# A change to a kernel

A Trainium2 kernel in raw Bass. Each change is traced through the code before it is run; then its result is given, and at the end why.

## The inputs

The reference program's inputs, by name, type and shape:

~~~text
x: float32 [6250, 256]
src: int32 [200000]
dst: int32 [200000]
edge_weight: float32 [200000]
L0_gnn_weight: float32 [256, 256]
L0_gnn_bias: float32 [256]
L0_mix_Wq: float32 [256, 256]
L0_mix_bq: float32 [256]
L0_mix_Wk: float32 [256, 256]
L0_mix_bk: float32 [256]
L0_mix_Wv: float32 [256, 256]
L0_mix_bv: float32 [256]
L0_mix_Wo: float32 [256, 256]
L0_mix_bo: float32 [256]
L0_mix_W1: float32 [256, 1024]
L0_mix_b1: float32 [1024]
L0_mix_W2: float32 [1024, 256]
L0_mix_b2: float32 [256]
L0_mix_ln1_g: float32 [256]
L0_mix_ln1_b: float32 [256]
L0_mix_ln2_g: float32 [256]
L0_mix_ln2_b: float32 [256]
L0_ffn_gamma: float32 [256]
L0_ffn_beta: float32 [256]
L0_ffn_Wr: float32 [256, 8]
L0_ffn_br: float32 [8]
L0_ffn_W1: float32 [8, 256, 512]
L0_ffn_b1: float32 [8, 512]
L0_ffn_W2: float32 [8, 512, 256]
L0_ffn_b2: float32 [8, 256]
~~~

## The kernel

This version passes the check below. Parts that the changes do not touch are left out, as marked.

~~~python
import concourse.bass as bass
# ... lines 2 to 7 stand in the diff
ACT = mybir.ActivationFunctionType
ds = bass.ds
P = 128
N = 6250
NE = 200000
D = 256
KC = D // P
# ... lines 15 to 18 left out
E = 8
H = 512
HC = H // P
EPS = 1e-5
NB = -(-N // P)
LASTN = N - (NB - 1) * P
GB = 4
FULL = NB // GB
# ... lines 27 to 44 left out
def wait(eng, sem, value, passed=None):
    eng.wait_ge(sem, value)
def wait_apart(eng, sem, value, passed):
    eng.wait_ge(sem, value)
    eng.sem_inc(passed, 1)
class Chain:
    def __init__(self, eng, sem, passed=None):
        self.eng, self.sem, self.base, self.off, self.k, self.passed = eng, sem, 0, 0, 0, passed
    def __call__(self, ins, apart=False):
        self.k += 1
        ins.then_inc(self.sem, 1)
        (wait_apart if apart else wait)(self.eng, self.sem, self.off + (self.base + self.k), self.passed)
    def turn(self, i, per):
        self.base, self.off, self.k = self.base + self.k, i * per, 0
    def end_turn(self, per):
        assert self.k == per, (self.k, per)
    def after(self, turns, per):
        self.base, self.off, self.k = self.base + turns * per, 0, 0
def over_groups(eng, chain, per, body):
    if chain is not None:
        chain.turn(0, 0)
    with eng.Fori(0, FULL) as g:
        if chain is not None:
            chain.off, chain.k = g * per, 0
        body(g, GB)
        if chain is not None:
            chain.end_turn(per)
# ... lines 72 to 81 stand in the diff
        def sem(name):
# ... lines 83 to 97 stand in the diff
        base = alloc(early, "base", [P, NB])
# ... lines 99 to 118 left out
        xn = mid[:, 0, :].rearrange("p (t d) -> p t d", t=GB)
# ... lines 120 to 124 left out
        wo_sb = alloc(early, "wo_sb", [P, KC, D])
# ... lines 126 to 132 stand in the diff
        kneg = alloc(early, "kneg", [P, 2, D])
        kphi = alloc(early, "kphi", [P, 2, D])
        vaug = alloc(early, "vaug", [P, 2, KC, P + 4])
        sup_sb = alloc(early, "sup_sb", [P, GB, D])
# ... lines 137 to 153 left out
        h1 = alloc(early, "h1", [P, GB, D])
        tmp = alloc(early, "tmp", [P, GB, D])
# ... lines 156 to 185 stand in the diff
        x_in = sem("x_in")
# ... lines 187 to 219 left out
        sup_read = sem("sup_read")
        sup_stored = sem("sup_stored")
        kvacc_done = sem("kvacc_done")
        kvbd_done = sem("kvbd_done")
        xn2_done = sem("xn2_done")
# ... lines 225 to 241 left out
        var2_done = sem("var2_done")
        std2_done = sem("std2_done")
        mix_done = sem("mix_done")
        tab_in = [sem(f"tab_in{h}") for h in range(2)]
        gathered = [sem(f"gathered{h}") for h in range(2)]
        hot_done = [sem(f"hot_done{h}") for h in range(2)]
# ... lines 248 to 282 stand in the diff
            split = (P - 1) * EC
# ... lines 284 to 288 left out
            sp.dma_start(R[:, 0:NB - 1, :], x[0:(NB - 1) * P, :].rearrange("(t p) d -> p t d", p=P)).then_inc(x_in, 16)
            sp.dma_start(R[0:LASTN, NB - 1, :], x[(NB - 1) * P:N, :]).then_inc(x_in, 16)
# ... lines 291 to 297 stand in the diff
            with nc.allow_non_contiguous_dma(reason="bias columns, a few kilobytes"):
# ... lines 299 to 301 left out
            def stage(it, h):
                col = it * (2 * SH) + h * SH
                sp.dma_start(st_rec[h][:, :, :], rec[:, ds(col, SH), :]).then_inc(staged[h], 16)
                sp.dma_start(st_pos[h][:, :], pos_i[:, ds(col, SH)]).then_inc(staged[h], 16)
# ... lines 306 to 314 left out
            def load_slots(it, h):
                sp.dma_start(st_tab[h][:, :, :], table[:, ds(it * (2 * HT) + h * HT, HT), :]).then_inc(tab_in[h], 16)
# ... lines 317 to 324 left out
            for h in range(2):
# ... lines 326 to 360 stand in the diff
            seq(pool.memset(ones[:, :], 1.0))
            seq(pool.iota(iota_row[:, :], [[1, P]], base=0, channel_multiplier=0, allow_small_or_imprecise_dtypes=True))
            seq(pool.iota(iota_g[:, :], [[1, NG]], base=0, channel_multiplier=0, allow_small_or_imprecise_dtypes=True))
            seq(pool.affine_select(out=ident[:, :], in_=ones[:, :], compare_op=ALU.is_equal, fill=0.0, base=0,
# ... lines 365 to 382 left out
            pool.wait_ge(sup_stored, 16 * (FULL + 1))
# ... lines 384 to 390 left out
            pool.wait_ge(mix_done, FULL + 1)
# ... lines 392 to 398 left out
        def _(pe):
# ... lines 400 to 411 left out
            def transposes(nb, source, banks, done):
                for c in range(KC):
                    for j in range(nb):
                        last = pe.transpose(ps[banks[c]][:, j * P:(j + 1) * P], source[:, j, c * P:(c + 1) * P], ident[:, :])
                last.then_inc(done, 1)
            pe.wait_ge(mixw_in, 16 * MIXW_DMAS)
# ... lines 418 to 449 left out
            def pass2(g, nb):
                T = nb * P
                pe.wait_ge(xn2_done, g + 1)
# ... lines 453 to 501 left out
            with pe.Fori(1, GATHER_STEPS) as it:
# ... lines 503 to 555 stand in the diff
            act.wait_ge(z_ready, 1)
# ... lines 557 to 560 left out
            act.activation(rstd[:, :], mv[:, :, 1], ACT.Sqrt, bias=eps_col[:, 0:1]).then_inc(std_done, 1)
            def copy_transposed(g, nb, wait, to, done):
                T = nb * P
                act.wait_ge(wait, g + 1)
                act.activation(to[:, 0, 0:T], ps[0][:, 0:T], ACT.Copy)
                act.activation(to[:, 1, 0:T], ps[1][:, 0:T], ACT.Copy).then_inc(done, 1)
            def pass1(g, nb):
                copy_transposed(g, nb, tr_done, xnT, trc_done)
                for j in range(nb):
                    n = g * GB + (j + 1)
                    act.wait_ge(kneg_done, n)
                    act.activation(kneg[:, j % 2, :], kneg[:, j % 2, :], ACT.Exp).then_inc(kexp_done, 1)
                    act.wait_ge(sup_done, n)
                    act.activation(sup_sb[:, j, :], ps[4 + j % 2 * 2][:, 0:D], ACT.Copy).then_inc(sup_read, 1)
                act.wait_ge(sup_read, g * GB + nb)
                act.dma_start(support[ds(g * (GB * P), nb * P), :].rearrange("(t p) d -> p t d", p=P),
                              sup_sb[:, 0:nb, :]).then_inc(sup_stored, 16)
                act.wait_ge(sup_stored, g * 16 + 16)
            over_groups(act, None, 0, pass1)
# ... lines 580 to 585 stand in the diff
                act.wait_ge(var1_done, g + 1)
                act.activation(grs[:, 0:nb], gmv[:, 0:nb, 1], ACT.Sqrt, bias=eps_col[:, 0:1]).then_inc(std1_done, 1)
                copy_transposed(g, nb, trh_done, hT, trhc_done)
                for f in range(FC):
# ... lines 590 to 596 stand in the diff
                for c in range(CARRY):
# ... lines 598 to 628 stand in the diff
            ebi, eai, eci = eb[:, :].bitcast(I32), ea[:, :].bitcast(I32), ec[:, :].bitcast(I32)
            seq(dve.memset(ebi[:, TAILE:EC], N))
            seq(dve.memset(eai[:, TAILE:EC], 0))
            dve.memset(ec[:, TAILE:EC], 0.0).then_inc(e_ready, 1)
            dve.memset(R[:, NB - 1, :], 0.0).then_inc(r_ready, 1)
# ... lines 634 to 652 left out
            dve.sem_inc(counts_done, 1)
# ... lines 654 to 659 left out
            dve.sem_inc(gb_done, 1)
# ... lines 661 to 673 left out
            dve.sem_inc(flags_done, 1)
# ... lines 675 to 690 left out
            dve.tensor_tensor(out=pos_i[:, 0:EC], in0=eci, in1=eb[:, :], op=ALU.add).then_inc(pos_done, 1)
# ... lines 692 to 696 left out
            dve.tensor_tensor(out=dest_i[:, :], in0=dest_f[:, :], in1=iota_g[:, :], op=ALU.add).then_inc(dest_done, 1)
# ... lines 698 to 709 left out
            dve.sem_inc(var_done, 1)
            dve.wait_ge(std_done, 1)
            seq(dve.reciprocal(out=rstd[:, :], in_=rstd[:, :]))
            def normalise(g, nb, to, source, dynamic):
                for j in range(nb):
                    n = g * GB + j
                    s = source[:, ds(n, 1), :].rearrange("p a d -> p (a d)") if dynamic else source[:, j, :]
                    last = dve.tensor_scalar(out=to[:, j, :], in0=s, scalar1=mv[:, ds(n, 1), 0:1].rearrange("p a d -> p (a d)"),
                                             scalar2=rstd[:, ds(n, 1)], op0=ALU.subtract, op1=ALU.mult)
                return last
            dve.wait_ge(mixw_in, 16 * MIXW_DMAS)
            def pass1(g, nb):
                normalise(g, nb, xn, R, True).then_inc(xn_done, 1)
                for j in range(nb):
# ... lines 724 to 731 left out
                    dve.tensor_tensor(out=vaug[:, j % 2, :, 0:P], in0=bank[:, D:2 * D].rearrange("p (c e) -> p c e", c=KC),
                                      in1=bkv_b[:, D:2 * D].rearrange("p (c e) -> p c e", c=KC), op=ALU.add).then_inc(kv_read, 1)
                    dve.wait_ge(kexp_done, n)
                    dve.scalar_tensor_tensor(out=kphi[:, j % 2, :], in0=kraw[:, j % 2, :], scalar=0.0, in1=kneg[:, j % 2, :],
                                             op0=ALU.max, op1=ALU.add).then_inc(kphi_done, 1)
# ... lines 737 to 745 left out
            def wide(row, nb):
                return row_b[:, row:row + 1, :].to_broadcast([P, nb, D])
            def layer_norm(nb, t, affine, to, var_ready, std_ready, g, s=stats, m=gmv, r=grs):
                for j in range(nb):
                    last = dve.bn_stats(out=s[:, j, :], in_=t[:, j, :])
                seq(last, apart=True)
                for j in range(nb):
                    last = dve.bn_aggr(out=m[:, j, :], in_=s[:, j, :])
                last.then_inc(var_ready, 1)
                dve.wait_ge(std_ready, g + 1)
                seq(dve.reciprocal(out=r[:, 0:nb], in_=r[:, 0:nb]))
                for j in range(nb):
                    if affine is None:
                        last = dve.tensor_scalar(out=to(j), in0=t[:, j, :], scalar1=m[:, j, 0:1], scalar2=r[:, j:j + 1],
                                                 op0=ALU.subtract, op1=ALU.mult)
                    else:
                        last = dve.scalar_tensor_tensor(out=t[:, j, :], in0=t[:, j, :], scalar=m[:, j, 0:1], in1=affine[0],
                                                        op0=ALU.subtract, op1=ALU.mult)
                if affine is not None:
                    seq(last)
                    for j in range(nb):
                        last = dve.scalar_tensor_tensor(out=to(j), in0=t[:, j, :], scalar=r[:, j:j + 1], in1=affine[1],
                                                        op0=ALU.mult, op1=ALU.add)
                return last
# ... lines 770 to 775 stand in the diff
                                      op0=ALU.add, op1=ALU.min).then_inc(qneg_done, 1)
                    last = dve.tensor_scalar(out=qphi[:, hh, 0:T], in0=ps[2 + hh][:, 0:T], scalar1=bq_col[:, hh:hh + 1], scalar2=0.0,
                                             op0=ALU.add, op1=ALU.max)
# ... lines 779 to 800 left out
                layer_norm(nb, tmp, (row_b[:, 2, :], row_b[:, 3, :]), lambda j: h1[:, j, :], var1_done, std1_done, g).then_inc(h1_done, 1)
                dve.wait_ge(trh_done, g + 1)
                dve.wait_ge(h1_done, g + 1)
                seq(dve.tensor_tensor(out=h1[:, 0:nb, :], in0=h1[:, 0:nb, :], in1=wide(1, nb), op=ALU.add))
                dve.wait_ge(ff2_done, g + 1)
                for q in range(-(-nb // 2)):
                    w = min(2, nb - 2 * q)
# ... lines 808 to 816 stand in the diff
                dve.wait_ge(tab_in[h], it * 16 + 16)
                if wait_free:
                    dve.wait_ge(summed[h], it * HALF_G)
                for k in range(HT):
                    last = dve.tensor_scalar(out=hot[h][:, k, :], in0=iota_row[:, :], scalar1=st_tab[h][:, k, 1:2],
                                             scalar2=st_tab[h][:, k, 2:3], op0=ALU.is_equal, op1=ALU.mult)
                last.then_inc(hot_done[h], 1)
            def carry_on(it, h, wait_stored):
                for q in range(HALF_G):
# ... lines 826 to 829 left out
                    dve.scalar_tensor_tensor(out=carry[:, c, :], in0=carry[:, (c - 1) % CARRY, :],
                                             scalar=keep[:, ds(it * CARRY + c, 1)], in1=ps[c][:, 0:D],
                                             op0=ALU.mult, op1=ALU.add).then_inc(carried, 1)
# ... lines 833 to 841 left out
            step(1, False, True)
# ... lines 843 to 904 stand in the diff
          "L0_mix_b2", "L0_mix_ln1_g", "L0_mix_ln1_b", "L0_mix_ln2_g", "L0_mix_ln2_b", "L0_ffn_gamma", "L0_ffn_beta",
# ... lines 906 to 920 left out
~~~

## The check

Each version is built for the chip and then run in the instruction-level simulator with its race detector on. The run must end, and the outputs must be finite and agree with the reference within bounds. A version can fail by a data race, a semaphore race, a deadlock, NaN or inf, wrong values, a read of memory that it has not written, or a refusal by the build. The simulator fills memory that was never written with NaN and refuses most reads of bytes that still belong to an earlier tile.

## Change 1, to the kernel above

~~~diff
--- before.py
+++ after.py
@@ -2,6 +2,7 @@
 from concourse import mybir
 from contextlib import ExitStack
 F32 = mybir.dt.float32
+F32R = mybir.dt.float32r
 I32 = mybir.dt.int32
 U32 = mybir.dt.uint32
 ALU = mybir.AluOpType
@@ -72,10 +73,31 @@
     if chain is not None:
         chain.after(FULL, per)
     body(FULL, 1)
+LO_CREDIT, GELU_CREDIT, DOWN_CREDIT, READ_CREDIT = 2, 1, 2 * GB, GB
+PREPARE_SEQ = 4 + 2 + 3 + 4 + 4
+def over_pairs(eng, chain, per, body):
+    assert FULL % 2 == 0
+    if chain is not None:
+        chain.turn(0, 0)
+    with eng.Fori(0, FULL // 2 - 1) as i:
+        if chain is not None:
+            chain.off, chain.k = i * per, 0
+        over_pairs.turn = i
+        for k in range(2):
+            body(i * 2 + k, k, GB, GB)
+        if chain is not None:
+            chain.end_turn(per)
+    if chain is not None:
+        chain.after(FULL // 2 - 1, per)
+    body(FULL - 2, 0, GB, GB)
+    body(FULL - 1, 1, GB, 1)
+    body(FULL, 0, 1, 0)
 def program(nc, x, src, dst, edge_weight, gnn_w, gnn_b, Wq, bq, Wk, bk, Wv, bv, Wo, bo,
             W1, b1, W2, b2, ln1_g, ln1_b, ln2_g, ln2_b, gamma, beta, Wr, br, eW1, eb1, eW2, eb2, out):
     support = nc.dram_tensor("support", (NB * P, D), F32).ap()
     slots = nc.dram_tensor("slots", (P * NT + (ECP - EC) * P, 4), F32).ap()
+    xnb = nc.dram_tensor("xnb", (NB * P, D), F32).ap()
+    resid = nc.dram_tensor("resid", (NB * P, D), F32).ap()
     agg = nc.dram_tensor("agg", ((NB + NG) * P, D), F32).ap()
     ctx = ExitStack()
     with ctx:
@@ -83,15 +105,15 @@
             return ctx.enter_context(nc.semaphore(name))
         def alloc(stack, name, shape, dt=F32):
             return stack.enter_context(nc.sbuf_tensor(name, shape, dt))
-        R = alloc(ctx, "R", [P, NB, D])
         ident = alloc(ctx, "ident", [P, P])
         iota_row = alloc(ctx, "iota_row", [P, P])
         ones = alloc(ctx, "ones", [P, P])
         eps_col = alloc(ctx, "eps_col", [P, 1])
-        mv = alloc(ctx, "mv", [P, NB, 2])
-        rstd = alloc(ctx, "rstd", [P, NB])
         ps = [ctx.enter_context(nc.psum_tensor(f"ps{i}", [P, 512], F32)) for i in range(8)]
         early = ExitStack()
+        R = alloc(early, "R", [P, NB, D])
+        mv = alloc(early, "mv", [P, NB, 2])
+        rstd = alloc(early, "rstd", [P, NB])
         rec = alloc(early, "rec", [P, ECP, 4])
         pos_i = alloc(early, "pos_i", [P, ECP], I32)
         cnt = alloc(early, "cnt", [P, NB])
@@ -126,7 +148,7 @@
         w1_sb = alloc(early, "w1_sb", [P, KC, FF])
         w2_sb = alloc(early, "w2_sb", [P, FC, D])
         bkv_b = alloc(early, "bkv_b", [P, 2 * D])
-        row_b = alloc(early, "row_b", [P, 6, D])
+        row_b = alloc(early, "row_b", [P, 7, D])
         bq_col = alloc(early, "bq_col", [P, KC])
         b1_col = alloc(early, "b1_col", [P, FC])
         kraw = alloc(early, "kraw", [P, 2, D])
@@ -156,30 +178,31 @@
         hT = alloc(early, "hT", [P, KC, GB * P])
         early.close()
         late = ExitStack()
-        zT = alloc(late, "zT", [P, NB, KC, P])
-        ew1_sb = alloc(late, "ew1_sb", [P, E, KC, H])
-        ew2_sb = alloc(late, "ew2_sb", [P, E, HC, D])
+        up_w = [alloc(late, f"up_w{k}", [P, E, KC, H], F32R) for k in range(2)]
+        down_w = [alloc(late, f"down_w{k}", [P, E, HC, D], F32R) for k in range(2)]
+        hid = alloc(late, "hid", [P, 2, GB * P])
+        hid_s = [alloc(late, f"hid_s{k}", [P, 2, HC, GB * P], F32R) for k in range(2)]
+        z_s = [alloc(late, f"z_s{k}", [P, 2, KC, GB * P], F32R) for k in range(2)]
+        work = alloc(late, "work", [P, 4, GB * D])
+        y = [work[:, k, :].rearrange("p (t d) -> p t d", d=D) for k in range(2)]
+        ag = work[:, 2, :].rearrange("p (t d) -> p t d", d=D)
+        xb = work[:, 3, :].rearrange("p (t d) -> p t d", d=D)
+        router_f = alloc(late, "router_f", [P, KC, E])
+        router_w = [alloc(late, f"router_w{k}", [P, KC, E], F32R) for k in range(2)]
         eb1_col = alloc(late, "eb1_col", [P, E * HC])
         eb2_sb = alloc(late, "eb2_sb", [E, D])
-        wr_sb = alloc(late, "wr_sb", [P, KC, E])
         br_b = alloc(late, "br_b", [P, E])
-        lrow_b = alloc(late, "lrow_b", [P, 3, D])
-        wfg = alloc(late, "wfg", [P, GB, E])
-        hid = alloc(late, "hid", [P, 2, HC, GB * P])
-        xg = hid[:, 0, 0:2, :].rearrange("p a (t d) -> p (a t) d", d=D)
-        ag = hid[:, 0, 2:4, :].rearrange("p a (t d) -> p (a t) d", d=D)
-        zg = hid[:, 1, 0:2, :].rearrange("p a (t d) -> p (a t) d", d=D)
-        zTg = hid[:, 1, 2:4, :].rearrange("p a (t d) -> p (a t) d", d=KC * P).rearrange("p t (c q) -> p t c q", c=KC)
+        lrow_b = alloc(late, "lrow_b", [P, 2, D])
         lstats = alloc(late, "lstats", [P, GB, 6])
         lmv = alloc(late, "lmv", [P, GB, 2])
         lrs = alloc(late, "lrs", [P, GB])
         logit = alloc(late, "logit", [P, GB, E])
         top = alloc(late, "top", [P, GB, 8])
         topi = alloc(late, "topi", [P, GB, 8], U32)
-        topf = alloc(late, "topf", [P, NB, 2])
-        gw = alloc(late, "gw", [P, NB, 4])
-        wfull = alloc(late, "wfull", [P, NB, E])
-        wtmp = alloc(late, "wtmp", [P, NB, E])
+        topf = alloc(late, "topf", [P, GB, 2])
+        gw = alloc(late, "gw", [P, GB, 4])
+        wfull = [alloc(late, f"wfull{k}", [P, GB, E]) for k in range(2)]
+        wtmp = alloc(late, "wtmp", [P, GB, E])
         wfT = alloc(late, "wfT", [E, GB * P])
         late.close()
         edges_in = sem("edges_in")
@@ -248,35 +271,37 @@
         summed = [sem(f"summed{h}") for h in range(2)]
         carried = sem("carried")
         agg_stored = [sem(f"agg_stored{c}") for c in range(CARRY)]
+        xnb_ready = sem("xnb_ready")
+        xnb_stored = sem("xnb_stored")
+        resid_stored = sem("resid_stored")
         late_in = sem("late_in")
-        ew_in = sem("ew_in")
-        rg_in = sem("rg_in")
-        rx_done = sem("rx_done")
-        varA_done = sem("varA_done")
-        stdA_done = sem("stdA_done")
-        varB_done = sem("varB_done")
-        stdB_done = sem("stdB_done")
+        stage_in = [sem(f"stage_in{k}") for k in range(2)]
+        whi_done = sem("whi_done")
+        wlo_done = sem("wlo_done")
+        group_in = [sem(f"group_in{k}") for k in range(2)]
+        var_t = sem("var_t")
+        std_t = sem("std_t")
         z_done = sem("z_done")
-        trz_done = sem("trz_done")
-        trzc_done = sem("trzc_done")
+        zt_done = sem("zt_done")
+        zhi_done = sem("zhi_done")
+        zlo_done = sem("zlo_done")
         logit_done = sem("logit_done")
-        logit_read = sem("logit_read")
         gap_done = sem("gap_done")
-        gexp_done = sem("gexp_done")
+        exp_done = sem("exp_done")
         wfull_done = sem("wfull_done")
-        wfg_done = sem("wfg_done")
         wft_done = sem("wft_done")
         wftc_done = sem("wftc_done")
         bias_done = sem("bias_done")
         bias_read = sem("bias_read")
         up_done = sem("up_done")
         gelu_done = sem("gelu_done")
+        hi_done = sem("hi_done")
+        lo_done = sem("lo_done")
         down_done = sem("down_done")
         down_read = sem("down_read")
-        y_done = sem("y_done")
-        out_stored = sem("out_stored")
-        MIXW_DMAS = 17
-        LATE_DMAS = 7
+        out_stored = [sem(f"out_stored{k}") for k in range(2)]
+        MIXW_DMAS = 18
+        LATE_DMAS = 6
         block = ctx.enter_context(nc.Block())
         @block.sync
         def _(sp):
@@ -291,7 +316,7 @@
             for w, a in ((wg_sb[:, :, :], gnn_w), (wkv_sb[:, :, 0:D], Wk), (wkv_sb[:, :, D:2 * D], Wv),
                          (wq_sb[:, :, :], Wq), (wo_sb[:, :, :], Wo), (w1_sb[:, :, :], W1), (w2_sb[:, :, :], W2)):
                 sp.dma_start(w, a.rearrange("(c p) n -> p c n", p=P)).then_inc(mixw_in, 16)
-            for n, a in enumerate((bo, b2, ln1_g, ln1_b, ln2_g, ln2_b)):
+            for n, a in enumerate((bo, b2, ln1_g, ln1_b, ln2_g, ln2_b, gnn_b)):
                 sp.dma_start(row_b[:, n, :], a.partition_broadcast(P)).then_inc(mixw_in, 16)
             sp.dma_start(bkv_b[:, 0:D], bk.partition_broadcast(P)).then_inc(mixw_in, 16)
             sp.dma_start(bkv_b[:, D:2 * D], bv.partition_broadcast(P)).then_inc(mixw_in, 16)
@@ -326,35 +351,54 @@
                 sp.wait_ge(gathered[h], GATHER_STEPS * 16 * HT)
             for c in range(CARRY):
                 sp.wait_ge(agg_stored[c], NG // CARRY * 16)
-            for n, a in enumerate((gnn_b, gamma, beta)):
+            sp.wait_ge(resid_stored, 16 * (FULL + 1))
+            sp.wait_ge(xnb_stored, 16 * (FULL + 1))
+            for n, a in enumerate((gamma, beta)):
                 sp.dma_start(lrow_b[:, n, :], a.partition_broadcast(P)).then_inc(late_in, 16)
             sp.dma_start(br_b[:, :], br.partition_broadcast(P)).then_inc(late_in, 16)
             sp.dma_start(eb2_sb[:, :], eb2).then_inc(late_in, 16)
-            sp.dma_start(wr_sb[:, :, :], Wr.rearrange("(c p) n -> p c n", p=P)).then_inc(late_in, 16)
+            sp.dma_start(router_f[:, :, :], Wr.rearrange("(c p) n -> p c n", p=P)).then_inc(late_in, 16)
             with nc.allow_non_contiguous_dma(reason="bias columns, a few kilobytes"):
                 sp.dma_start(eb1_col[:, :], eb1.rearrange("e (c p) -> p (e c)", p=P)).then_inc(late_in, 16)
-            def load_group(g, nb):
-                row = g * (GB * P)
+            for e in range(E):
+                if e >= 2:
+                    sp.wait_ge(wlo_done, 2 * (e - 1) + 1)
+                sp.dma_start(work[:, 2 * (e % 2), :].rearrange("p (c n) -> p c n", c=KC),
+                             eW1[e, :, :].rearrange("(c p) n -> p c n", p=P)).then_inc(stage_in[e % 2], 16)
+                sp.dma_start(work[:, 2 * (e % 2) + 1, :].rearrange("p (c n) -> p c n", c=HC),
+                             eW2[e, :, :].rearrange("(c p) n -> p c n", p=P)).then_inc(stage_in[e % 2], 16)
+            sp.wait_ge(wlo_done, 2 * E + 1)
+            def store_group(g, k, nb):
+                sp.wait_ge(down_read, g * (E * GB) + (E * nb + READ_CREDIT))
                 if nb == GB:
-                    sp.dma_start(xg[:, :, :], x[ds(row, GB * P), :].rearrange("(t p) d -> p t d", p=P)).then_inc(rg_in, 16)
+                    sp.dma_start(out[ds(g * (GB * P), GB * P), :].rearrange("(t p) d -> p t d", p=P),
+                                 y[k]).then_inc(out_stored[k], 16)
                 else:
-                    sp.dma_start(xg[0:LASTN, 0, :], x[row:N, :]).then_inc(rg_in, 16)
-                sp.dma_start(ag[:, 0:nb, :], agg[ds(row, nb * P), :].rearrange("(t p) d -> p t d", p=P)).then_inc(rg_in, 16)
-            load_group(0, GB)
-            sp.dma_start(ew1_sb[:, :, :, :], eW1.rearrange("e (c p) n -> p e c n", p=P)).then_inc(ew_in, 16)
-            sp.dma_start(ew2_sb[:, :, :, :], eW2.rearrange("e (c p) n -> p e c n", p=P)).then_inc(ew_in, 16)
-            with sp.Fori(1, FULL) as g:
-                sp.wait_ge(rx_done, g)
-                load_group(g, GB)
-            sp.wait_ge(rx_done, FULL)
-            load_group(FULL, 1)
-            with sp.Fori(0, FULL) as g:
-                sp.wait_ge(y_done, g + 1)
-                sp.dma_start(out[ds(g * (GB * P), GB * P), :].rearrange("(t p) d -> p t d", p=P),
-                             R[:, ds(g * GB, GB), :]).then_inc(out_stored, 16)
-            sp.wait_ge(y_done, FULL + 1)
-            sp.dma_start(out[FULL * GB * P:N, :], R[0:LASTN, NB - 1, :]).then_inc(out_stored, 16)
-            sp.wait_ge(out_stored, 16 * (FULL + 1))
+                    sp.dma_start(out[g * (GB * P):N, :], y[k][0:LASTN, 0, :]).then_inc(out_stored[k], 16)
+            def load_group(n, k, nb, before):
+                row = n * (GB * P)
+                if before:
+                    sp.wait_ge(zt_done, n * KC)
+                for to, a in ((ag, agg), (xb, xnb)):
+                    sp.dma_start(to[:, 0:nb, :], a[ds(row, nb * P), :].rearrange("(t p) d -> p t d", p=P)).then_inc(group_in[k], 16)
+                if before == 2:
+                    sp.wait_ge(out_stored[k], (n // 2 if isinstance(n, int) else before_pairs[0]) * 16)
+                sp.dma_start(y[k][:, 0:nb, :], resid[ds(row, nb * P), :].rearrange("(t p) d -> p t d", p=P)).then_inc(group_in[k], 16)
+            before_pairs = [0]
+            load_group(0, 0, GB, 0)
+            load_group(1, 1, GB, 1)
+            store_group(0, 0, GB)
+            with sp.Fori(1, FULL // 2) as i:
+                before_pairs[0] = i
+                load_group(i * 2, 0, GB, 2)
+                store_group(i * 2 - 1, 1, GB)
+                load_group(i * 2 + 1, 1, GB, 2)
+                store_group(i * 2, 0, GB)
+            load_group(FULL, 0, 1, 2)
+            store_group(FULL - 1, 1, GB)
+            store_group(FULL, 0, 1)
+            sp.wait_ge(out_stored[0], 16 * (FULL // 2 + 1))
+            sp.wait_ge(out_stored[1], 16 * (FULL // 2))
         @block.gpsimd
         def _(pool):
             seq = Chain(pool, pool_seq)
@@ -503,53 +547,80 @@
                 for h in range(2):
                     sum_half(it, h, True)
             pe.wait_ge(late_in, 16 * LATE_DMAS)
-            def route(g, nb):
-                pe.wait_ge(z_done, g + 1)
-                transposes(nb, zg, (2, 3), trz_done)
-                pe.wait_ge(trzc_done, g + 1)
+            def split_product(to, a, b, first=True, last=True):
+                for n, (s, m) in enumerate(((0, 0), (0, 1), (1, 0))):
+                    ins = pe.matmul(to, lhsT=a(s), rhs=b(m), start=(first and n == 0), stop=(last and n == 2))
+                return ins
+            def prepare(slot, n, k, nb):
+                if slot in (2, 3):
+                    c = slot - 2
+                    pe.wait_ge(z_done, n + 1)
+                    if c:
+                        pe.wait_ge(zlo_done, n * KC + 1)
+                    for j in range(nb):
+                        last = pe.transpose(ps[3][:, j * P:(j + 1) * P], ag[:, j, c * P:(c + 1) * P], ident[:, :])
+                    last.then_inc(zt_done, 1)
+                if slot == 4:
+                    pe.wait_ge(zlo_done, n * KC + KC)
+                    pe.wait_ge(wlo_done, 2 * E + 1)
+                    for j in range(nb):
+                        for c in range(KC):
+                            last = split_product(ps[3][:, j * E:(j + 1) * E], lambda s: z_s[s][:, k, c, j * P:(j + 1) * P],
+                                                 lambda m: router_w[m][:, c, :], c == 0, c == KC - 1)
+                    last.then_inc(logit_done, 1)
+                if slot == 6:
+                    pe.wait_ge(wfull_done, n + 1)
+                    for j in range(nb):
+                        last = pe.transpose(ps[3][0:E, j * P:(j + 1) * P], wfull[k][:, j, :], ident[:, :])
+                    last.then_inc(wft_done, 1)
+                if slot in (7, 8):
+                    h = slot - 7
+                    if h == 0:
+                        pe.wait_ge(wftc_done, n + 1)
+                    else:
+                        pe.wait_ge(bias_read, n * 2 + 1)
+                    for j in range(2 * h, min(nb, 2 * h + 2)):
+                        last = pe.matmul(ps[3][:, (j % 2) * D:(j % 2 + 1) * D], lhsT=wfT[:, j * P:(j + 1) * P],
+                                         rhs=eb2_sb[:, :], start=True, stop=True)
+                    if nb > 2 * h:
+                        last.then_inc(bias_done, 1)
+            def up(g, e, k, nb):
+                T = nb * P
+                for f in range(HC):
+                    c = e * HC + f
+                    if f == 0:
+                        pe.wait_ge(gelu_done, g * (E * HC) + (c + GELU_CREDIT))
+                    if f == 3:
+                        pe.wait_ge(gelu_done, g * (E * HC) + (c - 2 + GELU_CREDIT))
+                    for kc in range(KC):
+                        last = split_product(ps[f % 3][:, 0:T], lambda s: up_w[s][:, e, kc, f * P:(f + 1) * P],
+                                             lambda m: z_s[m][:, k, kc, 0:T], kc == 0, kc == KC - 1)
+                    last.then_inc(up_done, 1)
+            def down(g, e, nb):
+                pe.wait_ge(lo_done, g * (E * HC) + (e * HC + HC + LO_CREDIT))
                 for j in range(nb):
-                    for c in range(KC):
-                        last = pe.matmul(ps[4][:, j * E:(j + 1) * E], lhsT=zTg[:, j, c, :], rhs=wr_sb[:, c, :],
-                                         start=(c == 0), stop=(c == KC - 1))
-                last.then_inc(logit_done, 1)
-            over_groups(pe, None, 0, route)
-            pe.wait_ge(wfull_done, 1)
-            pe.wait_ge(ew_in, 32)
-            def experts(g, nb):
-                T = nb * P
-                pe.wait_ge(wfg_done, g + 1)
-                for j in range(nb):
-                    last = pe.transpose(ps[0][0:E, j * P:(j + 1) * P], wfg[:, j, :], ident[:, :])
-                last.then_inc(wft_done, 1)
-                pe.wait_ge(wftc_done, g + 1)
-                for j in range(nb):
-                    last = pe.matmul(ps[4 + j][:, 0:D], lhsT=wfT[:, j * P:(j + 1) * P], rhs=eb2_sb[:, :], start=True, stop=True)
-                last.then_inc(bias_done, 1)
-                def up(e):
+                    read = (e - 1) * nb + j + 1 if e else j + 1 - GB
+                    pe.wait_ge(down_read, g * (E * GB) + (read + READ_CREDIT))
                     for f in range(HC):
-                        if e:
-                            pe.wait_ge(gelu_done, g * (E * HC) + ((e - 1) * HC + f + 1))
-                        for c in range(KC):
-                            last = pe.matmul(ps[f][:, 0:T], lhsT=ew1_sb[:, e, c, f * P:(f + 1) * P],
-                                             rhs=zT[:, ds(g * GB, nb), c, :], start=(c == 0), stop=(c == KC - 1))
-                        last.then_inc(up_done, 1)
-                def down(e):
-                    pe.wait_ge(gelu_done, g * (E * HC) + (e + 1) * HC)
-                    for j in range(nb):
-                        if e == 0:
-                            pe.wait_ge(bias_read, g * GB + (j + 1))
-                        else:
-                            pe.wait_ge(down_read, g * (E * GB) + ((e - 1) * nb + j + 1))
-                        for f in range(HC):
-                            last = pe.matmul(ps[4 + j][:, 0:D], lhsT=hid[:, e % 2, f, j * P:(j + 1) * P],
-                                             rhs=ew2_sb[:, e, f, :], start=(f == 0), stop=(f == HC - 1))
-                        last.then_inc(down_done, 1)
-                up(0)
+                        last = split_product(ps[4 + j][:, 0:D], lambda s: hid_s[s][:, e % 2, f, j * P:(j + 1) * P],
+                                             lambda m: down_w[m][:, e, f, :], f == 0, f == HC - 1)
+                    last.then_inc(down_done, 1)
+            def group(g, k, nb, nb_next):
                 for e in range(E):
                     if e + 1 < E:
-                        up(e + 1)
-                    down(e)
-            over_groups(pe, None, 0, experts)
+                        up(g, e + 1, k, nb)
+                    elif nb_next:
+                        up(g + 1, 0, 1 - k, nb_next)
+                    down(g, e, nb)
+                    if e == 0:
+                        prepare(8, g, k, nb)
+                    if nb_next:
+                        prepare(e, g + 1, 1 - k, nb_next)
+            for slot in range(8):
+                prepare(slot, 0, 0, GB)
+            pe.wait_ge(wlo_done, 2 * E + 1)
+            up(0, 0, 0, GB)
+            over_pairs(pe, None, 0, group)
         @block.scalar
         def _(act):
             seq = Chain(act, act_seq)
@@ -580,6 +651,8 @@
             def pass2(g, nb):
                 T = nb * P
                 copy_transposed(g, nb, tr2_done, xnT, trc2_done)
+                act.wait_ge(xnb_ready, g + 1)
+                act.dma_start(xnb[ds(g * (GB * P), T), :].rearrange("(t p) d -> p t d", p=P), sup_sb[:, 0:nb, :]).then_inc(xnb_stored, 16)
                 for hh in range(KC):
                     act.wait_ge(qneg_done, g * KC + (hh + 1))
                     act.activation(qneg[:, hh, 0:T], qneg[:, hh, 0:T], ACT.Exp).then_inc(qexp_done, 1)
@@ -590,7 +663,11 @@
                     act.wait_ge(ff1_done, g * FC + (f + 1))
                     act.activation(uT[:, f, 0:T], ps[4 + f % 2][:, 0:T], ACT.Relu, bias=b1_col[:, f:f + 1]).then_inc(relu_done, 1)
                 act.wait_ge(var2_done, g + 1)
+                act.wait_ge(xnb_stored, g * 16 + 16)
                 act.activation(grs[:, 0:nb], gmv[:, 0:nb, 1], ACT.Sqrt, bias=eps_col[:, 0:1]).then_inc(std2_done, 1)
+                act.wait_ge(mix_done, g + 1)
+                act.dma_start(resid[ds(g * (GB * P), T), :].rearrange("(t p) d -> p t d", p=P), h1[:, 0:nb, :]).then_inc(resid_stored, 16)
+                act.wait_ge(resid_stored, g * 16 + 16)
             over_groups(act, None, 0, pass2)
             act.wait_ge(dest_done, 1)
             with act.Fori(0, GATHER_STEPS) as it:
@@ -598,31 +675,53 @@
                     where = act.value_load(dest_i[0:1, ds(it * CARRY + c, 1)], min_val=0, max_val=NB + NG - 1)
                     act.wait_ge(carried, it * CARRY + (c + 1))
                     act.dma_start(agg[ds(where * P, P), :], carry[:, c, :]).then_inc(agg_stored[c], 16)
-            def route(g, nb):
-                act.wait_ge(varA_done, g + 1)
-                act.activation(lrs[:, 0:nb], lmv[:, 0:nb, 1], ACT.Sqrt, bias=eps_col[:, 0:1]).then_inc(stdA_done, 1)
-                act.wait_ge(varB_done, g + 1)
-                act.activation(lrs[:, 0:nb], lmv[:, 0:nb, 1], ACT.Sqrt, bias=eps_col[:, 0:1]).then_inc(stdB_done, 1)
-                act.wait_ge(trz_done, g + 1)
-                for c in range(KC):
-                    ins = act.activation(zT[:, ds(g * GB, nb), c, :], ps[2 + c][:, 0:nb * P].rearrange("p (t q) -> p t q", q=P), ACT.Copy)
-                    last = act.activation(zTg[:, 0:nb, c, :], ps[2 + c][:, 0:nb * P].rearrange("p (t q) -> p t q", q=P), ACT.Copy)
-                last.then_inc(trzc_done, 1)
-            over_groups(act, None, 0, route)
-            act.wait_ge(gap_done, 1)
-            act.activation(gw[:, :, 1], gw[:, :, 0], ACT.Exp).then_inc(gexp_done, 1)
-            def experts(g, nb):
+            act.wait_ge(late_in, 16 * LATE_DMAS)
+            act.activation(router_w[0][:, :, :], router_f[:, :, :], ACT.Copy).then_inc(whi_done, 1)
+            for e in range(E):
+                act.wait_ge(stage_in[e % 2], 32 * (e // 2 + 1))
+                for n, w in enumerate((up_w, down_w)):
+                    act.activation(w[0][:, e, :, :].rearrange("p c n -> p (c n)"), work[:, 2 * (e % 2) + n, :],
+                                   ACT.Copy).then_inc(whi_done, 1)
+            def prepare(slot, n, k, nb):
                 T = nb * P
-                act.wait_ge(wft_done, g + 1)
-                act.activation(wfT[:, 0:T], ps[0][0:E, 0:T], ACT.Copy).then_inc(wftc_done, 1)
+                if slot == 0:
+                    act.wait_ge(var_t, n + 1)
+                    act.activation(lrs[:, 0:nb], lrs[:, 0:nb], ACT.Sqrt).then_inc(std_t, 1)
+                if slot in (2, 3):
+                    c = slot - 2
+                    act.wait_ge(zt_done, n * KC + (c + 1))
+                    act.activation(z_s[0][:, k, c, 0:T], ps[3][:, 0:T], ACT.Copy).then_inc(zhi_done, 1)
+                if slot == 5:
+                    act.wait_ge(gap_done, n + 1)
+                    act.activation(gw[:, 0:nb, 1], gw[:, 0:nb, 0], ACT.Exp).then_inc(exp_done, 1)
+                if slot == 6:
+                    act.wait_ge(wft_done, n + 1)
+                    act.activation(wfT[:, 0:T], ps[3][0:E, 0:T], ACT.Copy).then_inc(wftc_done, 1)
+            def hidden(g, e, nb):
+                T = nb * P
+                for f in range(HC):
+                    n = e * HC + f + 1
+                    act.wait_ge(up_done, g * (E * HC) + n)
+                    act.wait_ge(lo_done, g * (E * HC) + (n - 2 + LO_CREDIT))
+                    act.activation(hid[:, f % 2, 0:T], ps[f % 3][:, 0:T], ACT.Gelu,
+                                   bias=eb1_col[:, e * HC + f:e * HC + f + 1]).then_inc(gelu_done, 1)
+                    if f == 0:
+                        used = (e - 1) * nb if e >= 2 else (e - 1) * GB
+                        act.wait_ge(down_done, g * (E * GB) + (used + DOWN_CREDIT))
+                    act.wait_ge(gelu_done, g * (E * HC) + (n + GELU_CREDIT))
+                    act.activation(hid_s[0][:, e % 2, f, 0:T], hid[:, f % 2, 0:T], ACT.Copy).then_inc(hi_done, 1)
+            def group(g, k, nb, nb_next):
                 for e in range(E):
-                    for f in range(HC):
-                        act.wait_ge(up_done, g * (E * HC) + (e * HC + f + 1))
-                        if f == 0 and e >= 2:
-                            act.wait_ge(down_done, g * (E * GB) + (e - 1) * nb)
-                        act.activation(hid[:, e % 2, f, 0:T], ps[f][:, 0:T], ACT.Gelu,
-                                       bias=eb1_col[:, e * HC + f:e * HC + f + 1]).then_inc(gelu_done, 1)
-            over_groups(act, None, 0, experts)
+                    if e + 1 < E:
+                        hidden(g, e + 1, nb)
+                    elif nb_next:
+                        hidden(g + 1, 0, nb_next)
+                    if nb_next:
+                        prepare(e, g + 1, 1 - k, nb_next)
+            for slot in range(8):
+                prepare(slot, 0, 0, GB)
+            hidden(0, 0, GB)
+            over_pairs(act, None, 0, group)
         @block.vector
         def _(dve):
             seq = Chain(dve, dve_seq, dve_passed)
@@ -770,6 +869,8 @@
             def pass2(g, nb):
                 T = nb * P
                 normalise(g, nb, xn, R, True).then_inc(xn2_done, 1)
+                dve.wait_ge(xn2_done, g + 1)
+                dve.tensor_tensor(out=sup_sb[:, 0:nb, :], in0=xn[:, 0:nb, :], in1=wide(6, nb), op=ALU.add).then_inc(xnb_ready, 1)
                 dve.wait_ge(q_done, g + 1)
                 for hh in range(KC):
                     dve.tensor_scalar(out=qneg[:, hh, 0:T], in0=ps[2 + hh][:, 0:T], scalar1=bq_col[:, hh:hh + 1], scalar2=0.0,
@@ -808,9 +909,10 @@
                     last = dve.tensor_tensor(out=tmp[:, 2 * q:2 * q + w, :], in0=h1[:, 2 * q:2 * q + w, :],
                                              in1=ps[6 + q][:, 0:w * D].rearrange("p (t d) -> p t d", d=D), op=ALU.add)
                 seq(last)
-                layer_norm(nb, tmp, (row_b[:, 4, :], row_b[:, 5, :]),
-                           lambda j: R[:, ds(g * GB + j, 1), :].rearrange("p a d -> p (a d)"), var2_done, std2_done, g).then_inc(mix_done, 1)
-            PASS2_SEQ = 13
+                seq(layer_norm(nb, tmp, (row_b[:, 4, :], row_b[:, 5, :]), lambda j: tmp[:, j, :], var2_done, std2_done, g))
+                dve.tensor_tensor(out=h1[:, 0:nb, :], in0=tmp[:, 0:nb, :], in1=R[:, ds(g * GB, nb), :], op=ALU.add).then_inc(mix_done, 1)
+            PASS2_SEQ = 14
+            dve.wait_ge(sup_stored, 16 * (FULL + 1))
             over_groups(dve, seq, PASS2_SEQ, pass2)
             dve.wait_ge(mix_done, FULL + 1)
             def select(it, h, wait_free):
@@ -843,62 +945,113 @@
             with dve.Fori(2, GATHER_STEPS) as it:
                 step(it, True, True)
             carry_on(GATHER_STEPS - 1, 1, True)
-            dve.wait_ge(late_in, 16 * LATE_DMAS)
-            def route(g, nb):
-                dve.wait_ge(rg_in, g * 32 + 32)
-                seq(normalise(g, nb, zg, xg, False))
-                seq(dve.tensor_tensor(out=ag[:, 0:nb, :], in0=ag[:, 0:nb, :], in1=zg[:, 0:nb, :], op=ALU.add))
-                seq(dve.tensor_tensor(out=ag[:, 0:nb, :], in0=ag[:, 0:nb, :], in1=lrow_b[:, 0:1, :].to_broadcast([P, nb, D]), op=ALU.add))
-                seq(dve.scalar_tensor_tensor(out=ag[:, 0:nb, :], in0=ag[:, 0:nb, :], scalar=0.0, in1=xg[:, 0:nb, :],
-                                             op0=ALU.max, op1=ALU.add))
-                seq(dve.tensor_tensor(out=R[:, ds(g * GB, nb), :], in0=R[:, ds(g * GB, nb), :], in1=ag[:, 0:nb, :], op=ALU.add))
-                dve.sem_inc(rx_done, 1)
-                seq(dve.tensor_copy(out=zg[:, 0:nb, :], in_=R[:, ds(g * GB, nb), :]))
-                seq(layer_norm(nb, zg, None, lambda j: zg[:, j, :], varA_done, stdA_done, g, lstats, lmv, lrs))
-                layer_norm(nb, zg, (lrow_b[:, 1, :], lrow_b[:, 2, :]), lambda j: zg[:, j, :], varB_done, stdB_done, g,
-                           lstats, lmv, lrs).then_inc(z_done, 1)
-                dve.wait_ge(logit_done, g + 1)
-                seq(dve.tensor_tensor(out=logit[:, 0:nb, :], in0=ps[4][:, 0:nb * E].rearrange("p (t e) -> p t e", e=E),
-                                      in1=br_b[:, None, :].to_broadcast([P, nb, E]), op=ALU.add), apart=True)
+            dve.sem_inc(lo_done, LO_CREDIT)
+            dve.sem_inc(gelu_done, GELU_CREDIT)
+            dve.sem_inc(down_done, DOWN_CREDIT)
+            dve.sem_inc(down_read, READ_CREDIT)
+            dve.wait_ge(whi_done, 1)
+            dve.tensor_tensor(out=router_w[1][:, :, :], in0=router_f[:, :, :], in1=router_w[0][:, :, :].bitcast(F32),
+                              op=ALU.subtract).then_inc(wlo_done, 1)
+            for e in range(E):
+                for n, w in enumerate((up_w, down_w)):
+                    dve.wait_ge(whi_done, 2 * e + n + 2)
+                    dve.tensor_tensor(out=w[1][:, e, :, :].rearrange("p c n -> p (c n)"), in0=work[:, 2 * (e % 2) + n, :],
+                                      in1=w[0][:, e, :, :].rearrange("p c n -> p (c n)").bitcast(F32),
+                                      op=ALU.subtract).then_inc(wlo_done, 1)
+            def prepare(slot, n, k, nb, pair):
+                T = nb * P
+                if slot == 0:
+                    dve.wait_ge(group_in[k], pair * 48 + 48)
+                    seq(dve.tensor_tensor(out=xb[:, 0:nb, :], in0=ag[:, 0:nb, :], in1=xb[:, 0:nb, :], op=ALU.add))
+                    seq(dve.scalar_tensor_tensor(out=y[k][:, 0:nb, :], in0=xb[:, 0:nb, :], scalar=0.0, in1=y[k][:, 0:nb, :],
+                                                 op0=ALU.max, op1=ALU.add))
+                    for j in range(nb):
+                        last = dve.bn_stats(out=lstats[:, j, :], in_=y[k][:, j, :])
+                    seq(last, apart=True)
+                    for j in range(nb):
+                        last = dve.bn_aggr(out=lmv[:, j, :], in_=lstats[:, j, :])
+                    seq(last)
+                    dve.tensor_scalar(out=lrs[:, 0:nb], in0=lmv[:, 0:nb, 1], scalar1=1.0 + EPS, scalar2=EPS * EPS,
+                                      op0=ALU.mult, op1=ALU.add).then_inc(var_t, 1)
+                if slot == 1:
+                    dve.wait_ge(std_t, n + 1)
+                    seq(dve.reciprocal(out=lrs[:, 0:nb], in_=lrs[:, 0:nb]))
+                    for j in range(nb):
+                        last = dve.scalar_tensor_tensor(out=ag[:, j, :], in0=y[k][:, j, :], scalar=lmv[:, j, 0:1],
+                                                        in1=lrow_b[:, 0, :], op0=ALU.subtract, op1=ALU.mult)
+                    seq(last)
+                    for j in range(nb):
+                        last = dve.scalar_tensor_tensor(out=ag[:, j, :], in0=ag[:, j, :], scalar=lrs[:, j:j + 1],
+                                                        in1=lrow_b[:, 1, :], op0=ALU.mult, op1=ALU.add)
+                    last.then_inc(z_done, 1)
+                if slot in (2, 3):
+                    c = slot - 2
+                    dve.wait_ge(zhi_done, n * KC + (c + 1))
+                    dve.tensor_tensor(out=z_s[1][:, k, c, 0:T], in0=ps[3][:, 0:T], in1=z_s[0][:, k, c, 0:T].bitcast(F32),
+                                      op=ALU.subtract).then_inc(zlo_done, 1)
+                if slot == 4:
+                    dve.wait_ge(logit_done, n + 1)
+                    seq(dve.tensor_tensor(out=logit[:, 0:nb, :], in0=ps[3][:, 0:nb * E].rearrange("p (t e) -> p t e", e=E),
+                                          in1=br_b[:, None, :].to_broadcast([P, nb, E]), op=ALU.add), apart=True)
+                    for j in range(nb):
+                        last = dve.max(out=top[:, j, :], in_=logit[:, j, :])
+                    seq(last, apart=True)
+                    for j in range(nb):
+                        last = dve.max_index(out=topi[:, j, :], in_max=top[:, j, :], in_values=logit[:, j, :])
+                    seq(last)
+                    dve.tensor_tensor(out=gw[:, 0:nb, 0], in0=top[:, 0:nb, 1], in1=top[:, 0:nb, 0], op=ALU.subtract).then_inc(gap_done, 1)
+                if slot == 5:
+                    seq(dve.tensor_copy(out=topf[:, 0:nb, :], in_=topi[:, 0:nb, 0:2]))
+                    dve.wait_ge(exp_done, n + 1)
+                    seq(dve.tensor_scalar(out=gw[:, 0:nb, 2], in0=gw[:, 0:nb, 1], scalar1=1.0, scalar2=None, op0=ALU.add))
+                    seq(dve.reciprocal(out=gw[:, 0:nb, 2], in_=gw[:, 0:nb, 2]))
+                    seq(dve.tensor_tensor(out=gw[:, 0:nb, 3], in0=gw[:, 0:nb, 1], in1=gw[:, 0:nb, 2], op=ALU.mult))
+                    for m, to in enumerate((wfull[k], wtmp)):
+                        seq(dve.tensor_tensor(out=to[:, 0:nb, :], in0=iota_row[:, None, 0:E].to_broadcast([P, nb, E]),
+                                              in1=topf[:, 0:nb, m:m + 1].to_broadcast([P, nb, E]), op=ALU.is_equal))
+                        seq(dve.tensor_tensor(out=to[:, 0:nb, :], in0=to[:, 0:nb, :],
+                                              in1=gw[:, 0:nb, 2 + m:3 + m].to_broadcast([P, nb, E]), op=ALU.mult))
+                    dve.tensor_tensor(out=wfull[k][:, 0:nb, :], in0=wfull[k][:, 0:nb, :], in1=wtmp[:, 0:nb, :],
+                                      op=ALU.add).then_inc(wfull_done, 1)
+                    dve.wait_ge(wfull_done, n + 1)
+                if slot in (7, 8):
+                    h = slot - 7
+                    if nb > 2 * h:
+                        w = min(2, nb - 2 * h)
+                        dve.wait_ge(bias_done, n * 2 + (h + 1))
+                        dve.tensor_tensor(out=y[k][:, 2 * h:2 * h + w, :], in0=y[k][:, 2 * h:2 * h + w, :],
+                                          in1=ps[3][:, 0:w * D].rearrange("p (t d) -> p t d", d=D), op=ALU.add).then_inc(bias_read, 1)
+                        dve.wait_ge(bias_read, n * 2 + (h + 1))
+            def low_parts(g, e, nb):
+                for f in range(HC):
+                    dve.wait_ge(hi_done, g * (E * HC) + (e * HC + f + 1))
+                    dve.tensor_tensor(out=hid_s[1][:, e % 2, f, 0:nb * P], in0=hid[:, f % 2, 0:nb * P],
+                                      in1=hid_s[0][:, e % 2, f, 0:nb * P].bitcast(F32), op=ALU.subtract).then_inc(lo_done, 1)
+            def add_expert(g, e, k, nb):
                 for j in range(nb):
-                    seq(dve.max(out=top[:, j, :], in_=logit[:, j, :]), apart=True)
-                    seq(dve.max_index(out=topi[:, j, :], in_max=top[:, j, :], in_values=logit[:, j, :]), apart=True)
-                seq(dve.tensor_tensor(out=gw[:, ds(g * GB, nb), 0], in0=top[:, 0:nb, 1], in1=top[:, 0:nb, 0], op=ALU.subtract))
-                seq(dve.tensor_copy(out=topf[:, ds(g * GB, nb), :], in_=topi[:, 0:nb, 0:2]))
-            over_groups(dve, seq, 6 + 2 + 1 + 3 + 1 + 2 * GB + 2, route)
-            dve.sem_inc(gap_done, 1)
-            dve.wait_ge(gexp_done, 1)
-            seq(dve.tensor_scalar(out=gw[:, :, 2], in0=gw[:, :, 1], scalar1=1.0, scalar2=None, op0=ALU.add))
-            seq(dve.reciprocal(out=gw[:, :, 2], in_=gw[:, :, 2]))
-            seq(dve.tensor_tensor(out=gw[:, :, 3], in0=gw[:, :, 1], in1=gw[:, :, 2], op=ALU.mult))
-            def spread(to, k):
-                seq(dve.tensor_tensor(out=to[:, :, :], in0=iota_row[:, None, 0:E].to_broadcast([P, NB, E]),
-                                      in1=topf[:, :, k:k + 1].to_broadcast([P, NB, E]), op=ALU.is_equal))
-                seq(dve.tensor_tensor(out=to[:, :, :], in0=to[:, :, :], in1=gw[:, :, 2 + k:3 + k].to_broadcast([P, NB, E]), op=ALU.mult))
-            spread(wfull, 0)
-            spread(wtmp, 1)
-            dve.tensor_tensor(out=wfull[:, :, :], in0=wfull[:, :, :], in1=wtmp[:, :, :], op=ALU.add).then_inc(wfull_done, 1)
-            dve.wait_ge(wfull_done, 1)
-            def experts(g, nb):
-                def block_of(a, j):
-                    return a[:, ds(g * GB + j, 1), :].rearrange("p a d -> p (a d)")
-                dve.tensor_copy(out=wfg[:, 0:nb, :], in_=wfull[:, ds(g * GB, nb), :]).then_inc(wfg_done, 1)
-                dve.wait_ge(bias_done, g + 1)
-                for j in range(nb):
-                    dve.tensor_tensor(out=block_of(R, j), in0=block_of(R, j), in1=ps[4 + j][:, 0:D], op=ALU.add).then_inc(bias_read, 1)
-                dve.wait_ge(bias_read, g * GB + nb)
+                    n = e * nb + j + 1
+                    dve.wait_ge(down_done, g * (E * GB) + (n + DOWN_CREDIT))
+                    if e:
+                        dve.wait_ge(down_read, g * (E * GB) + (n - nb + READ_CREDIT))
+                    dve.scalar_tensor_tensor(out=y[k][:, j, :], in0=ps[4 + j][:, 0:D], scalar=wfull[k][:, j, e:e + 1],
+                                             in1=y[k][:, j, :], op0=ALU.mult, op1=ALU.add).then_inc(down_read, 1)
+            def group(g, k, nb, nb_next):
+                pair = g // 2 if isinstance(g, int) else over_pairs.turn
                 for e in range(E):
-                    for j in range(nb):
-                        n = g * (E * GB) + (e * nb + j + 1)
-                        dve.wait_ge(down_done, n)
-                        if e:
-                            dve.wait_ge(down_read, n - nb)
-                        dve.scalar_tensor_tensor(out=block_of(R, j), in0=ps[4 + j][:, 0:D],
-                                                 scalar=wfull[:, ds(g * GB + j, 1), e:e + 1].rearrange("p a e -> p (a e)"),
-                                                 in1=block_of(R, j), op0=ALU.mult, op1=ALU.add).then_inc(down_read, 1)
-                dve.wait_ge(down_read, g * (E * GB) + E * nb)
-                dve.sem_inc(y_done, 1)
-            over_groups(dve, None, 0, experts)
+                    if e + 1 < E:
+                        low_parts(g, e + 1, nb)
+                    elif nb_next:
+                        low_parts(g + 1, 0, nb_next)
+                    add_expert(g, e, k, nb)
+                    if e == 0:
+                        dve.wait_ge(down_read, g * (E * GB) + (nb + READ_CREDIT))
+                        prepare(8, g, k, nb, pair)
+                    if nb_next:
+                        prepare(e, g + 1, 1 - k, nb_next, pair + k)
+            for slot in range(8):
+                prepare(slot, 0, 0, GB, 0)
+            low_parts(0, 0, GB)
+            over_pairs(dve, seq, 2 * PREPARE_SEQ, group)
 _OUT = ("out", (N, D))
 _NAMES = ["x", "src", "dst", "edge_weight", "L0_gnn_weight", "L0_gnn_bias", "L0_mix_Wq", "L0_mix_bq", "L0_mix_Wk",
           "L0_mix_bk", "L0_mix_Wv", "L0_mix_bv", "L0_mix_Wo", "L0_mix_bo", "L0_mix_W1", "L0_mix_b1", "L0_mix_W2",
~~~

### Trace

1. The diff in order.
 - New F32R, credits, PREPARE_SEQ, `over_pairs`, and DRAM `xnb` and `resid`.
 - R, mv, rstd move into `early`; row_b gets a seventh row.
 - The late buffers become hi/lo F32R weights, hid, hid_s, z_s, work, and two wfull.
 - Semaphores are renamed; MIXW_DMAS is 18 and LATE_DMAS 6.
 - SP: gnn_b row, two new waits, staging of expert weights, and load/store of groups.
 - PE: `split_product`, `prepare`, `up`, `down`, `group`. Banks: 0-2 up, 3 prepare, 4-7 down.
 - ACT: stores of xnb and resid, weight rounding, `hidden`.
 - DVE: xnb sum, h1 as residual, PASS2_SEQ 14, credits, low parts, `add_expert`.

2. Constants. NB = 49, FULL = 12, LASTN = 106. `over_pairs` loops i = 0..4 (groups 0-9), then runs 10, 11 and 12 (nb = 1). Mix DMAs were 17; one more row makes 18. Late DMAs: two rows, br, eb2, Wr, eb1 = 6. Both match.

3. Late space, bytes per partition. up_w 65536, down_w 65536, hid 4096, hid_s 32768, z_s 16384, work 16384: 200704. The small ones: router 192, eb1 128, eb2 1024, br 32, lrow 2048, lstats 96, lmv 32, lrs 16, logit/top/topi 384, topf 32, gw 64, wfull 256, wtmp 128, wfT 2048: 6480. Permanent: 512·3 + 4 = 1540. Total 208724. The Trainium skill's SBUF page gives about 208 KiB usable, so about 4,100 bytes remain. It fits, with room for small alignment padding. The early sum cannot be formed; it grows by 1024 for row_b, while R only changes stack.

4. Pass 2, xn and sup_sb. DVE waits `xn2_done` g+1, then writes sup_sb. Could the pass 1 DMA still read it? `dve.wait_ge(sup_stored, 16 * (FULL + 1))` precedes the loop. For g+1, could the xnb DMA still read it? ACT waits `xnb_stored` g*16+16 before giving std2_done, and DVE waits std2_done within turn g. Ordered. Row 6 is gnn_b, covered by mixw_in.

5. h1 and resid. The output layer norm now goes into tmp under one more `seq`, so 13 becomes 14. h1 = tmp + R, with R still x. ACT stores h1 after mix_done and waits resid_stored. The next write to h1 by `layer_norm` follows std1_done of the next turn, which ACT gives only after that wait. For the last turn, the gather stage starts on mix_done while the resid DMA may still read h1. Do gather buffers alias h1? h1 is its own `alloc(early, ...)`, not a view of mid; the declarations of the gather buffers are left out, so no overlap is shown.

6. Start of the late region. SP waits all agg_stored, resid_stored and xnb_stored before any late DMA. ACT writes router_w only after late_in, DVE writes only after whi_done 1, so the removed DVE late_in wait is covered through ACT. PE waits late_in.

7. Weight staging. e=0 uses work 0 and 1, e=1 uses 2 and 3; e=2 waits wlo_done 3 (router plus two of e=0), e=7 waits 13 (experts 0-5). ACT waits stage_in 32 per use, the full count of both DMAs. DVE waits whi_done 2e+n+2: 2 for the first, 17 for the last. The end is wlo_done 17 = 2E+1, before any y, ag or xb load.

8. Credits. Can ACT's gelu increment be confused with the credit? PE's first `up` waits gelu_done 1 while ACT still needs up_done 1, so only the credit meets it. `hidden(0,0)` f=0 waits lo_done 1, met by 2. down_done at e=0 waits 4 and at e=1 waits 8, both met by the credit of 8; at e=2, 12, which is expert 0 complete. PE's first down waits lo_done 6, whose increments follow all the credits in DVE's stream. No ambiguous wait appears.

9. Up banks. f=0 waits all earlier gelus plus credit, freeing banks 0-2. f=3 reuses bank 0 and waits gelu number e·4+1 plus credit, exactly the f=0 read. hid[:, f%2] is rewritten only after lo_done n-2. hid_s parity is rewritten after down of expert e-2. For g=12: e=0 waits 384-4+8, meaning expert 6 of group 11; e=1 waits all of group 11; e=2 waits one more. Right with nb = 1.

10. Down banks. `down(g,0)` for block j waits g·32-4+j+1+4: the add of the prior group's expert 7, block j. Within the group it waits (e-1)·nb+j+1. DVE's own y read waits down_read n-nb. All match.

11. Bank 3. Slot 3 waits zlo_done n·2+1, after both the ACT and the DVE read; DVE reads only after zhi_done, so the two readers do not collide. Logits wait zlo_done n·2+2; each logit block finishes its own accumulation before the next start, so a cleared bit hurts nothing. The wfull transpose follows DVE's logit read through wfull_done; bias matmuls follow wftc_done and bias_read. Slot 8 ends before slot 1 of the next group signals z_done. At n=12 slot 8 waits bias_read 25, which slot 7 supplies.

12. Loads and stores. Load n waits zt_done 2n, so ag is free, and xb was read earlier. y for n=2 waits out_stored[0] 16; n=3 waits out_stored[1] 16, issued earlier in the same trip; n=12 waits 96, six stores. group_in waits are pair·48+48: g=0 prepares group 1 with pair 0, g=1 prepares group 2 with pair 1, g=11 prepares 12 with pair 6. Final waits 16·7 and 16·6 match the stores.

13. Is there a cycle? `hidden(e+1)` needs down(e-1), which needs add(e-2) and low(e-1); all precede on their queues. Each slot's producer sits in an earlier or equal position after up(e+1) and low(e+1). Load 2 needs `zt_done` 4, which group 0's turn supplies, and of the stores only store 0, so slot 0 in group 1 can proceed. None found.

14. Chain count. Slot 0: 4; slot 1: 2; slot 4: 3; slot 5: 4+4. That is 17, two per trip 34. The prelude's 17 go into base by `turn(0, 0)`.

15. z_s[1-k] and wfull[1-k] are rewritten after PE's last `up` of group g-1 (before zt_done in PE order) and after DVE's adds. The tail of each earlier op on DVE is separated by chain waits.

16. Arithmetic and operands. Two norms collapse into sqrt(var(1+eps)+eps²), which is correct algebra. Three products hi·hi, hi·lo, lo·hi keep near fp32 accuracy. Both matmul operands are F32R, written with that dtype by ACT or DVE; output is fp32 in one bank. Each VectorE op has at most one PSUM tensor.

17. Weighing. No fault follows from the printed lines. The riskiest new access is the reuse of work for y, ag and xb after staging, closed by `sp.wait_ge(wlo_done, 2 * E + 1)`; the residual doubts are the unseen gather-buffer placement beside the last h1 store and the builder's view of F32R. The forecast is a pass.

Verdict before the run: it passes the check (chance of passing: 77 in 100).

### Result

The version passed the check.

## Why change 1 passed

A near version failed with a data race:

~~~text
RaceCondition: Single-core race (core 0)
WRITE(sup_sb) without proper synchronization with prior op READ(sup_sb) that updates sup_stored to 208, but this WRITE only waited on sup_stored >= 192. The prior op is SDMA packets on HWDGE queue of Activation (qActDynamicHW) engines 0,1,2,3,4,5,6,7,8,9,10,11,12,13,14,15 (#28 on engine 0).
Prior Instruction I-4108 : ACT DMACopy wait:S[sup_read]>=49 out=[dt.float32@support_set+1572864:[[256, 128], [1, 256]]] in=[dt.float32@sup_sb_set:[[1024, 128], [1, 256]]] queue=qActDynamicHW mode=Copy oob_is_err=True cce_op=AluOpType.bypass single_packet=False ant_dge_precooked=True  update:S[sup_stored]+=16
[cut]
~~~

From that version to this one:

~~~diff
--- before.py
+++ after.py
@@ -352,7 +352,6 @@
             for c in range(CARRY):
                 sp.wait_ge(agg_stored[c], NG // CARRY * 16)
-            for k in range(2):
-                sp.wait_ge(resid_stored, 16 * (FULL + 1))
-                sp.wait_ge(xnb_stored, 16 * (FULL + 1))
+            sp.wait_ge(resid_stored, 16 * (FULL + 1))
+            sp.wait_ge(xnb_stored, 16 * (FULL + 1))
             for n, a in enumerate((gamma, beta)):
                 sp.dma_start(lrow_b[:, n, :], a.partition_broadcast(P)).then_inc(late_in, 16)
@@ -364,5 +363,5 @@
             for e in range(E):
                 if e >= 2:
-                    sp.wait_ge(wlo_done, 2 * (e - 1))
+                    sp.wait_ge(wlo_done, 2 * (e - 1) + 1)
                 sp.dma_start(work[:, 2 * (e % 2), :].rearrange("p (c n) -> p c n", c=KC),
                              eW1[e, :, :].rearrange("(c p) n -> p c n", p=P)).then_inc(stage_in[e % 2], 16)
@@ -914,4 +913,5 @@
                 dve.tensor_tensor(out=h1[:, 0:nb, :], in0=tmp[:, 0:nb, :], in1=R[:, ds(g * GB, nb), :], op=ALU.add).then_inc(mix_done, 1)
             PASS2_SEQ = 14
+            dve.wait_ge(sup_stored, 16 * (FULL + 1))
             over_groups(dve, seq, PASS2_SEQ, pass2)
             dve.wait_ge(mix_done, FULL + 1)
~~~

`pass2` now makes VectorE overwrite `sup_sb`, which pass 1 used as the source of the `support` stores. The new write waits only for `xn2_done`, VectorE's own increment, so nothing in the loop orders the first turn against the last pass 1 store.

The near version shows this. Its message names ACT's DMA at `support` offset 1572864, which is 12·4·128·256, the store of group 12. That DMA takes `sup_stored` to 208 = 16·13, while the write had only waited for 192 = 16·12. The 192 is likely inherited: ACT waits for it at the end of turn 11, before the `kexp_done` of turn 12 on which VectorE waits. ACT's wait for 208 comes after its last pass 1 increment to VectorE, so it protects nothing there.

The passing version adds `dve.wait_ge(sup_stored, 16 * (FULL + 1))` before `over_groups(dve, seq, PASS2_SEQ, pass2)`. The two versions differ elsewhere too, in lines that do not order `sup_sb`: repeated waits are dropped, and the `wlo_done` wait before restaging `work` rises by one to count the router's increment. Without that one, the `eW2` load for e=2 could start before VectorE had read expert 0's second half of `work`; the message shown does not report this. Later turns are held by `act.wait_ge(xnb_stored, g * 16 + 16)`, which precedes the `std2_done` that VectorE needs.

The message supplies the two counts. The rule agrees with the Trainium skill's DMA page: only the full completion count shows that a transfer has finished.

On a chip. No chip run of this version is shown, and a pass in the simulator leaves that open.

The trace in hindsight. The forecast was right. Step 4 decided it: it asked whether the pass 1 DMA could still read `sup_sb` and closed this with the wait for 208, then closed the later turns through `xnb_stored`. Step 17 ranked the reuse of `work` after staging as the riskiest access, although the near version's reported race was at `sup_sb`; the near version's wait during staging was also one short, and step 7 counted the passing value correctly.



Step 5 rested on left-out gather buffer declarations, and step 16 on the builder's view of F32R. The pass settles both for the build and the simulator only. The early space total, which step 3 could not form, was accepted by the build.

To carry over. When a change gives a buffer a new writer in a later phase, check that this writer's engine waits for the last DMA of the earlier phase that reads the buffer, or for a signal given after another engine's wait for that DMA; a wait on the issuing engine after its last signal to the writer, direct or through another engine, does not cover it.
